# A change to a kernel

A Trainium2 kernel in raw Bass. Each change is traced through the code before it is run; then its result is given, and at the end why.

## The inputs

The reference program's inputs, by name, type and shape:

~~~text
x: float32 [12500, 256]
src: int32 [200000]
dst: int32 [200000]
edge_weight: float32 [200000]
L0_gnn_W1: float32 [256, 256]
L0_gnn_b1: float32 [256]
L0_gnn_W2: float32 [256, 256]
L0_gnn_b2: float32 [256]
L0_ffn_router_w: float32 [8, 256]
L0_ffn_w1: float32 [8, 256, 256]
L0_ffn_b1: float32 [8, 256]
L0_ffn_w2: float32 [8, 256, 256]
L0_ffn_b2: float32 [8, 256]
~~~

## The kernel

This version passes the check below. Parts that the changes do not touch are left out, as marked.

~~~python
from contextlib import ExitStack
import concourse.bass as bass
from concourse import mybir
F32 = mybir.dt.float32
I32 = mybir.dt.int32
U32 = mybir.dt.uint32
ALU = mybir.AluOpType
ACT = mybir.ActivationFunctionType
AX = mybir.AxisListType
P = 128
N, D, NEDGE, NEXP = 12500, 256, 200000, 8
KD = D // P
NB = -(-N // P)
NP = NB * P
LAST = N - (NB - 1) * P
GE = 512
GT = GE // P
R = 4
MR = 5
NI = 98
NG = NI * R
NT = NG * GT
LO, HI = 16, 6
W = LO * HI
GQ = 98
# ... lines 26 to 29 left out
PAD = P
DUMMY = PAD + NP
ACCW = DUMMY + P
DTOP, DNONE = NB + 1, NB
# ... lines 34 to 38 left out
YS = 14
SG = 8
QG = 4
ST = SG * GT
NS = NG // SG
SB = 10
# ... lines 45 to 51 stand in the diff
        return ctx.enter_context(nc.sbuf_tensor(name, shape, dt))
    def pb(name):
        return ctx.enter_context(nc.psum_tensor(name, [P, 512], F32))
    def sem(name):
        return ctx.enter_context(nc.semaphore(name))
# ... lines 57 to 67 stand in the diff
        return wbuf[0:GQ, n * GW:(n + 1) * GW].rearrange("q (c e) -> q c e", c=GC)
    dst_f, src_f, ew_g, rel_g = (edges_at(n) for n in range(4))
    dst_i, src_i = dst_f.bitcast(I32), src_f.bitcast(I32)
    at = [0]
    def behind(words, parts=P):
        v = wbuf[0:parts, at[0]:at[0] + words]
        at[0] += words
        return v
# ... lines 76 to 80 left out
    at[0] = 3 * GW
    winT = behind(GC * W, GQ)
    degT = behind(P, NB)
    mean2, dif, sq = behind(NB), behind(NB), behind(NB)
# ... lines 85 to 90 stand in the diff
    at2 = [0]
    def tile(words):
        v = work[:, at2[0]:at2[0] + words]
        at2[0] += words
        return v
    x2, tok, free, lin = tile(D), tile(D), tile(D), tile(D)
    tokS = [tile(KD * P).rearrange("p (k n) -> p k n", k=KD) for u in range(2)]
    front = [tile(D) for u in range(2)]
# ... lines 99 to 112 stand in the diff
    relT = sb("relT", [P, NT])
    ewT = sb("ewT", [P, NT])
    msg = sb("msg", [P, MR * GT, D])
    sel = sb("sel", [P, R * GT, W])
# ... lines 117 to 129 left out
    xrel = sb("xrel", [P, GT])
    ident = sb("ident", [P, P])
    iota = sb("iota", [P, P])
# ... lines 133 to 135 left out
    gbase = sb("gbase", [GQ, GC])
    gextra = sb("gextra", [GQ, GC])
    gcol = sb("gcol", [GQ, GC])
# ... lines 139 to 145 stand in the diff
    rwT = sb("rwT", [P, KD, NEXP])
    b1_s = sb("b1_s", [P, NEXP, KD])
# ... lines 148 to 157 stand in the diff
    halfi = sb("halfi", [P, 1], I32)
    rs = sb("rs", [P, 1])
# ... lines 160 to 170 left out
    part = [pb(f"part{i}") for i in range(2)]
    psG, psT = pb("psG"), pb("psT")
    psH = [pb(f"psH{i}") for i in range(2)]
    psY = [pb(f"psY{i}") for i in range(2)]
# ... lines 175 to 181 stand in the diff
    ps_tab, ps_h1, ps_y2 = psG[:, D:2 * D], psT[:, 0:D], psT[:, D:2 * D]
    ps_tok, ps_lg = psT[:, 0:D], psT[:, D:D + NEXP]
    held = {e: sem(f"held_{n}") for e, n in ((nc.vector, "dve"), (nc.scalar, "act"), (nc.tensor, "pe"), (nc.sync, "sp"), (nc.gpsimd, "pool"))}
    def hold(eng):
        eng.sem_inc(held[eng], 1)
# ... lines 187 to 192 left out
    s_const = sem("s_const")
    s_spare = sem("s_spare")
    s_wts = sem("s_wts")
    s_experts = sem("s_experts")
    s_chain = sem("s_chain")
# ... lines 198 to 201 left out
    s_edgeC = sem("s_edgeC")
# ... lines 203 to 226 left out
    s_rwt = sem("s_rwt")
    s_x = [sem(f"s_xin{j}") for j in range(NB // XS)]
    s_std = sem("s_std")
# ... lines 230 to 235 stand in the diff
    s_y1out = [sem(f"s_y1out{i}") for i in range(YS)]
    s_msg = [sem(f"s_msg{r}") for r in range(MR)]
    s_sel = sem("s_sel")
    s_part = sem("s_part")
    s_added = sem("s_added")
    s_xfree = [sem(f"s_xfree{l}") for l in range(2)]
    s_xidx = [sem(f"s_xidx{l}") for l in range(2)]
    s_xmsg = [sem(f"s_xmsg{l}") for l in range(2)]
    s_xsel = [sem(f"s_xsel{l}") for l in range(2)]
    s_xpart = [sem(f"s_xpart{l}") for l in range(2)]
# ... lines 246 to 255 left out
    s_y2C = sem("s_y2C")
    s_y2out = sem("s_y2out")
# ... lines 258 to 276 left out
    block = ctx.enter_context(nc.Block())
    def words(eng, ap, n, low, high, why="they were worked out of node numbers below N, within these bounds"):
        _, v = nc.values_load_multi_w_load_instructions(ap, engines=[eng.engine], min_val=low, max_val=high,
                                                        skip_runtime_bounds_check_because=why)
# ... lines 281 to 288 stand in the diff
        return words(eng, tslot[0:1, t, k - 1:k], 1, low, high)[0]
    class Slot:
        def __init__(self, k, u, pair=None, col=None, entry=None, row=None):
            self.k, self.u, self.pair = k, u, (k + u) // 2 if pair is None else pair
            self.col, self.entry, self.row = col, entry, row
    def late(eng, l, body):
        def places(n):
            if isinstance(n, int) and n == 0 and l == 1:
# ... lines 297 to 307 stand in the diff
        elif count > 0:
            eng.wait_ge(s, count)
    def stand(eng, slot):
# ... lines 311 to 317 left out
    def _(sp):
        sp.wait_ge(s_pads, 1)
        for dram, tile, landed in ((dst, dst_i, s_dst), (ew, ew_g, s_ew), (src, src_i, s_src)):
            sp.dma_start(tile[:, 0:FULLC, :], dram[0:FULLC * GQ * GE].rearrange("(c q e) -> q c e", q=GQ, e=GE)).then_inc(landed, 16)
            tail = dram[FULLC * GQ * GE:FULLC * GQ * GE + RESTQ * GE]
            sp.dma_start(tile[0:RESTQ, FULLC, :], tail.rearrange("(q e) -> q e", e=GE)).then_inc(landed, 16)
# ... lines 324 to 331 left out
        def further(l):
            with sp.Fori(0, NG) as g:
                sp.wait_ge(s_xfree[l], g + 1)
                hold(sp)
                sp.dma_start(xidx[:, :], srcT[:, bass.ds(g * GT, GT)]).then_inc(s_xidx[l], 16)
        def store_y2(s):
            sp.wait_ge(s_y2, s.k)
            wait(sp, s_y2out, s.k * 16 - 16)
            stand(sp, s)
            sp.dma_start(ytab[1][bass.ds(s.col - PAD, P), :], yS[s.u][:, :]).then_inc(s_y2out, 16)
        def load_x2(s):
            wait(sp, s_x2, s.k - 2)
            stand(sp, s)
            sp.dma_start(xS[s.u][:, :], x[bass.ds(s.row, P), :]).then_inc(s_xl[s.u], 16)
        def store_out(s):
            sp.wait_ge(s_yadd, s.k * NEXP)
            wait(sp, s_out, s.k * 16 - 16)
            stand(sp, s)
            sp.dma_start(out[bass.ds(s.row, P), :], res[s.u][:, :]).then_inc(s_out, 16)
# ... lines 351 to 366 stand in the diff
                slots[k] = Slot(k, k % 2, row=slot_word(sp, ROW, k))
                load_x2(slots[k])
            if k > 2:
                store_out(slots.pop(k - 2))
        with sp.If(general(sp) > 0):
            further(1)
            late(sp, 1, both)
            sp.wait_ge(s_out, (NI + NB) * 16)
        sp.wait_ge(s_out, NI * 16)
    @block.gpsimd
    def _(pool):
        pool.memset(ident[:, :], 0.0).then_inc(s_const, 1)
        pool.iota(iota[:, :], [[1, P]], base=0, channel_multiplier=0, allow_small_or_imprecise_dtypes=True).then_inc(s_const, 1)
# ... lines 380 to 385 stand in the diff
            pool.wait_ge(s_edgeC, 2 * (((t + 1) * ST - 1) // (GQ * GT)) + 2)
            pool.tensor_tensor(whi[:, h, :, :], whi[:, h, :, :], ewT[:, t * ST:(t + 1) * ST].unsqueeze(2).broadcast_to([P, ST, HI]),
                               ALU.mult).then_inc(s_whi, 1)
            if 2 * SB <= t < 2 * SB + GC:
# ... lines 390 to 395 stand in the diff
                for h in range(2):
                    pool.wait_ge(s_hieq, j * 2 + h + 1)
                    hold(pool)
# ... lines 399 to 401 left out
        for l in range(2):
            if l == 0:
                for k in range(YS):
# ... lines 405 to 420 stand in the diff
                    for j in range(GT):
# ... lines 422 to 428 stand in the diff
        for n, (a, c) in enumerate(turns):
            tile = (relT, ewT, srcT, dstT)[a]
            act.wait_ge(s_edgeT, n + 1)
            act.activation(tile[:, c * GQ * GT:(c + 1) * GQ * GT].rearrange("p (q j) -> p j q", j=GT),
                           (psH[n % 2])[:, 0:GT * GQ].rearrange("p (j q) -> p j q", j=GT), ACT.Copy).then_inc(s_edgeC, 1)
        act.wait_ge(s_gout, 3)
        with nc.allow_non_contiguous_dma(reason="784 words, once"):
            for n, t in enumerate((gmax, gbase, gextra)):
                act.dma_start(gtab[n, :].rearrange("(c q) -> q c", q=GQ), t[:, :]).then_inc(s_grow, 16)
        for l, (w, b) in enumerate(((gw1, gb1), (gw2, gb2))):
            act.dma_start(gw[l][:, :, :], w.rearrange("(k p) n -> p k n", p=P)).then_inc(s_wts, 16)
            act.dma_start(gb[l][:, :], b.rearrange("(o n) -> o n", o=1).broadcast_to([P, D])).then_inc(s_wts, 16)
# ... lines 441 to 443 left out
        act.dma_start(rows, gtab.rearrange("(o t) g -> o t g", o=1)).then_inc(s_gready, 16)
# ... lines 445 to 481 left out
        act.activation(cols[:, 0:OH], cbanks[0][0:W, 0:OH], ACT.Copy).then_inc(s_colsA, 1)
# ... lines 483 to 490 left out
        with nc.allow_non_contiguous_dma(reason="256 words, once"):
            act.dma_start(dtab.rearrange("b p -> p b"), dinv[:, NB - 2:NB]).then_inc(s_dtab, 16)
# ... lines 493 to 500 stand in the diff
                wait(act, s_y2C, s.k - 2)
            stand(act, s)
            act.activation(aggS[:, :, :], accT[:, :, bass.ds(s.col, P)], ACT.Copy).then_inc(s_agg[l], 1)
        def hidden1(s):
            act.wait_ge(s_h1T, s.k)
            wait(act, s_tab, s.k - 1)
            stand(act, s)
            act.activation(h1T[:, :, :], ps_h1.rearrange("p (k n) -> p k n", k=KD), ACT.Copy).then_inc(s_h1C, 1)
        def table2(s):
            act.wait_ge(s_tab, s.k)
            wait(act, s_y2out, (s.k - 2) * 16)
            wait(act, s_y2T, s.k - 2)
            stand(act, s)
            act.activation(yS[s.u][:, :], ps_tab, ACT.Copy).then_inc(s_y2, 1)
        def back(s, taken):
            act.wait_ge(s_y2T, s.k)
            act.wait_ge(s_agg[0], taken)
            stand(act, s)
            act.activation(accT[:, :, bass.ds(s.col, P)], ps_y2.rearrange("p (k n) -> p k n", k=KD), ACT.Copy).then_inc(s_y2C, 1)
# ... lines 520 to 530 left out
        def gelu(s, e):
            act.wait_ge(s_h, (s.k - 1) * NEXP + e + 1)
            wait(act, s_y, (s.k - 1) * NEXP + e - 1)
# ... lines 534 to 546 left out
            for e in range(NEXP):
                gelu(s, e)
# ... lines 549 to 568 stand in the diff
        for k in range(1, NI + 2):
            s = Slot(k, k % 2, col=slot_word(act, C2, k)) if k <= NI else None
            if last:
# ... lines 572 to 578 stand in the diff
                    gelu(last, e)
            if s:
# ... lines 581 to 590 left out
    def _(pe):
        pe.sem_inc(s_degmm, 2)
        pe.wait_ge(s_const, 3)
# ... lines 594 to 615 left out
        def node_columns(c):
            pe.wait_ge(s_winC, c + 1)
            pe.wait_ge(s_onehot, c + 1)
            for u in range(2):
                to = min(OC, (u + 1) * OH)
# ... lines 621 to 625 left out
        for t in range(NS):
# ... lines 627 to 629 left out
            for u in range(SG // QG):
                at_col = (t % SB * (SG // QG) + u) * QG * HI
                for k in range(GT):
                    lo4, hi4 = u * QG * GT + k * QG, slice(u * QG * GT + k, (u + 1) * QG * GT, GT)
                    m = pe.matmul(wbanks[t // SB][0:QG * LO, at_col:at_col + QG * HI],
# ... lines 635 to 640 stand in the diff
                pe.wait_ge(s_wts, 6 * 16)
                for k in range(KD):
                    pe.transpose(psT[:, k * NEXP:(k + 1) * NEXP], rw_s[:, k * P:(k + 1) * P], ident[0:NEXP, 0:NEXP])
                pe.transpose(psT[:, 32:32 + NEXP * KD], b1_r, ident[0:NEXP * KD, 0:NEXP * KD]).then_inc(s_rwt, 1)
# ... lines 645 to 649 left out
        pe.wait_ge(s_rwt, 3)
# ... lines 651 to 683 left out
        def sums(l, s):
# ... lines 685 to 741 left out
        def project(s, e):
            pe.wait_ge(s_gelu, (s.k - 1) * NEXP + e + 1)
            wait(pe, s_yadd, (s.k - 1) * NEXP + e - 1)
# ... lines 745 to 748 left out
        def products(slot, tile0, sel0):
            for h in range(KD):
                for j in range(GT):
                    m = pe.matmul(slot[:, h * W:(h + 1) * W], msg[:, tile0 + j, h * P:(h + 1) * P], sel[:, sel0 + j, :],
# ... lines 753 to 761 stand in the diff
            if l == 1:
# ... lines 763 to 777 stand in the diff
            turn_h1(s)
            table2(s)
            turn_y2(s)
        def late1(s):
# ... lines 782 to 784 left out
            for e in range(NEXP):
                hidden(s, e)
# ... lines 787 to 805 stand in the diff
        turn_y2(s)
# ... lines 807 to 820 stand in the diff
                group(1, R * i)
            if last:
# ... lines 823 to 858 left out
    def _(v):
        n_chain = [0]
        def link(ins):
            n_chain[0] += 1
            ins.then_inc(s_chain, 1)
            v.wait_ge(s_chain, n_chain[0])
        v.memset(dst_i[:, FULLC, :], N - 1)
        v.memset(src_i[:, FULLC, :], 0)
        v.memset(ew_g[:, FULLC, :], 0.0)
        v.memset(xblock(NB - 1), 0.0)
# ... lines 869 to 875 stand in the diff
        v.wait_ge(s_dst, 48)
        link(v.tensor_copy(dst_f, dst_i))
# ... lines 878 to 882 left out
        for c in range(GC):
            v.tensor_scalar(rel_g[:, c, :], dst_f[:, c, :], gbase[:, c:c + 1], None, ALU.subtract).then_inc(s_rel, 1)
        v.wait_ge(s_src, 48)
        v.tensor_copy(src_f, src_i).then_inc(s_srcf, 1)
        def digits(numbers, low, tiles=slice(0, NT), by_number=False):
            link(v.tensor_copy(hi_i[:, tiles], numbers[:, tiles]))
            to, frm = lo_i[:, tiles], hi_i[:, tiles]
            if by_number:
                to = to.rearrange("p (s k r) -> p s k r", k=GT, r=QG)
# ... lines 892 to 899 left out
        def ends():
# ... lines 901 to 910 left out
            v.sem_inc(s_gout, 3)
        def tables():
            v.wait_ge(s_gready, 16)
# ... lines 914 to 947 stand in the diff
        def statistics(i):
            v.wait_ge(s_x[2 * i // XS], XS * 16)
# ... lines 950 to 952 left out
        for t in range(NS):
            h = t % 2
            if (t + 1) * ST > have:
                v.wait_ge(s_edgeC, 2 * chunks + 1)
# ... lines 957 to 960 left out
            wait(v, s_wmm, t - 1)
# ... lines 962 to 969 left out
            if 3 * SB <= t < 3 * SB + GC:
                c = t - 3 * SB
                v.wait_ge(s_iota, c + 1)
                v.tensor_scalar(onehot[0:GQ, c, :], onehot[0:GQ, c, :], gcol[:, c:c + 1], None, ALU.is_equal).then_inc(s_onehot, 1)
# ... lines 974 to 985 left out
        v.wait_ge(s_square, NH)
        v.tensor_scalar(mean2[:, 1:NB:2], minus_mean, -2.0, None, ALU.mult)
# ... lines 988 to 998 stand in the diff
        with v.If(general(v) > 0):
            links_before = n_chain[0]
            digits(dstT, P.bit_length() - 1)
            v.sem_inc(s_digits, 1)
# ... lines 1003 to 1008 left out
        with v.Else():
            v.sem_inc(s_chain, n_chain[0] - links_before)
        link(v.tensor_scalar(degT, degs, 1.0, None, ALU.add))
        v.sem_inc(s_degT, 1)
# ... lines 1013 to 1018 left out
        v.sem_inc(s_dinv, 1)
        link(v.tensor_tensor(lnsc_f, lnscale, dinv[:, 0:NB], ALU.mult))
        link(v.scalar_tensor_tensor(lnbi_f, mean2, -0.5, lnsc_f, ALU.mult, ALU.mult))
        v.sem_inc(s_y1C, XS)
        for b in range(NB):
            wait(v, s_y1out[b % YS], b // YS * 16)
            wait(v, s_y1T, b - YS + 1)
# ... lines 1026 to 1032 stand in the diff
                                    ewT[:, g * GT + j:g * GT + j + 1], ALU.is_equal, ALU.mult)
            t.then_inc(s_sel, 1)
        def add(q, base):
# ... lines 1036 to 1067 stand in the diff
            def __init__(self, s):
                self.s, self.at, self.n = s, (s.k - 1) * CH, 0
            def __call__(self, ins):
                self.n += 1
                ins.then_inc(s_ln, 1)
                v.wait_ge(s_ln, self.at + self.n)
                stand(v, self.s)
            def end(self):
                assert self.n < CH
                v.sem_inc(s_ln, CH - self.n)
        def linear(l, s):
            v.wait_ge(s_lin[l], s.k)
            stand(v, s)
            v.scalar_tensor_tensor((lin, x2)[l][:, :], ps_lin, dinv[:, bass.ds(s.entry, 1)], gb[l][:, :], ALU.mult, ALU.add)\
                .then_inc(s_linD[l], 1)
        def hidden1(s):
            v.wait_ge(s_linD[0], s.k)
            wait(v, s_h1T, s.k - 1)
            stand(v, s)
            v.tensor_scalar(h1[:, :], lin[:, :], 0.0, dinv[:, bass.ds(s.entry, 1)], ALU.max, ALU.mult).then_inc(s_h1, 1)
# ... lines 1088 to 1168 left out
                share(s, e, NEXP)
        v.wait_ge(s_wts, 6 * 16)
# ... lines 1171 to 1208 stand in the diff
                    v.wait_ge(s_b2, NEXP * 16)
                for e in range(4):
# ... lines 1211 to 1260 left out
def kernel(**inputs):
# ... lines 1262 to 1266 left out
    for name in _INS:
        a = np.ascontiguousarray(inputs[name])
        arrays[f"in_{name}"] = a
        args.append(nc.dram_tensor(f"in_{name}", a.shape, mybir.dt.from_np(a.dtype), kind="ExternalInput").ap())
# ... lines 1271 to 1274 left out
~~~

## The check

Each version is built for the chip and then run in the instruction-level simulator with its race detector on. The run must end, and the outputs must be finite and agree with the reference within bounds. A version can fail by a data race, a semaphore race, a deadlock, NaN or inf, wrong values, a read of memory that it has not written, or a refusal by the build. The simulator fills memory that was never written with NaN and refuses most reads of bytes that still belong to an earlier tile.

## Change 1, to the kernel above

~~~diff
--- before.py
+++ after.py
@@ -45,7 +45,35 @@
 LOW = (W - LO) // LO
 OC = NP // LO + LOW
 OH = -(-OC // 2)
+DENSE = (27,)
+PH = len(DENSE)
+GD = sum(DENSE)
+ND = GD * GT
+FIRST = [sum(DENSE[:p]) for p in range(PH + 1)]
+WT = 4
+DW = 65
+KW = WT * NB
+TB = 6
+PER = [R - 1] * GD + [R] * (NI - GD)
+CUM = [sum(PER[:i]) for i in range(NI + 1)]
+NG1 = CUM[NI]
+NS1 = 98
+NSL = max(NS1, NI)
+RATE = 3
+assert NG1 == NG - GD and GD < NI and ND <= D and KW <= 512 and NS1 >= NI and GD <= GQ
 assert NB % 2 == 0 and NG * GE >= NEDGE and FULLC == GC - 1 and R * GT == 16 and NI == NB == YS * (NI // YS) == 2 * NS and NG == NS * SG == GQ * QG and QG == GC
+def dense_places():
+    tile_at, block_at, sum_at, n = [], [], [], R
+    for groups in DENSE:
+        tile_at += range(n, n + groups * GT)
+        n += groups * GT + 1
+        block_at += [n + b // RATE for b in range(NB)]
+        n = block_at[-1] + 1
+        sum_at.append(n)
+        n += 3
+    return tile_at, block_at, sum_at
+TILE_AT, BLOCK_AT, SUM_AT = dense_places()
+assert SUM_AT[-1] < NG1 - R
 def build(nc, x, src, dst, ew, gw1, gb1, gw2, gb2, rw, ew1, eb1, ew2, eb2, out):
     ctx = ExitStack()
     def sb(name, shape, dt=F32):
@@ -57,11 +85,12 @@
     ytab = [nc.dram_tensor(f"ytab{l}", [NP + l * P, D], F32).ap() for l in range(2)]
     gtab = nc.dram_tensor("gtab", [3, NG], F32).ap()
     dtab = nc.dram_tensor("dtab", [2, P], F32).ap()
+    ptab = nc.dram_tensor("ptab", [1, 1], F32).ap()
     accbuf = sb("accbuf", [P, KD * ACCW])
     accT = accbuf[:, :].rearrange("p (k n) -> p k n", k=KD)
-    spare = [accbuf[0:1, 0:P], accbuf[0:1, PAD + NP:PAD + NP + 2 * P], accbuf[0:1, KD * ACCW - P:KD * ACCW]]
-    ready, valid = spare[0][:, 0:NI], spare[2][:, 0:NI]
-    cmax, cmax_i = spare[1][:, 0:NI], spare[1][:, P:P + NI].bitcast(I32)
+    first_edge, final_edge = accT[:, 0, 0:PAD], accT[:, 1, 0:PAD]
+    valid = accbuf[0:1, PAD + NP:PAD + NP + 2 * P][:, 0:2 * NSL].rearrange("o (l s) -> o l s", l=2)
+    small = accbuf[0:1, KD * ACCW - P:KD * ACCW]
     wbuf = sb("wbuf", [P, 2 * NEXP * KD * D])
     GW = GC * GE
     def edges_at(n):
@@ -85,6 +114,12 @@
     lnscale, lnbias, lnsc_f, lnbi_f = behind(NB), behind(NB), dif, sq
     zeros = behind(3 * W)
     assert at[0] <= 4 * GW and GC * OC <= GC * 2 * OH
+    mat = wbuf[:, 0:(DW + WT - 1) * NB]
+    at[0] = (DW + WT - 1) * NB
+    key_s = [behind(KW) for u in range(2)]
+    low_s = [behind(P) for u in range(2)]
+    iota_k = behind(KW)
+    assert at[0] <= 4 * GW
     w1_s = wbuf[:, 0:NEXP * KD * D].rearrange("p (e k n) -> p e k n", e=NEXP, k=KD)
     w2_s = wbuf[:, NEXP * KD * D:].rearrange("p (e k n) -> p e k n", e=NEXP, k=KD)
     work = sb("work", [P, 11 * D])
@@ -99,14 +134,17 @@
     hS = tile(2 * KD * P).rearrange("p (u k n) -> p u k n", u=2, k=KD)
     aggS = tile(KD * P).rearrange("p (k n) -> p k n", k=KD)
     assert at2[0] == 11 * D
+    hS2 = work[:, 8 * D:10 * D]
+    rows_in = [front[0], front[1], hS2[:, 0:D], hS2[:, D:2 * D], x2, work[:, 5 * D:6 * D]]
+    assert len(rows_in) == TB
     at2[0] = 0
     def row(words):
         return tile(words)[0:1, :]
     rows = row(3 * NG).rearrange("o (t g) -> o t g", t=3)
     ones_row = row(NG)
     xcum = row(NG + 1)
-    taken = row(NI + 1)
-    slotf = row(5 * NI).rearrange("o (t s) -> o t s", t=5)
+    taken = row(2 * (NSL + 1)).rearrange("o (l s) -> o l s", l=2)
+    slotf = row(5 * NSL).rearrange("o (t s) -> o t s", t=5)
     plain = row(1)
     assert at2[0] <= 11 * D
     srcT = sb("srcT", [P, NT], I32)
@@ -139,7 +177,10 @@
     tbase = sb("tbase", [1, NG], I32)
     textra = sb("textra", [1, NG + 1], I32)
     tgeneral = sb("tgeneral", [1, 1], I32)
-    tslot = sb("tslot", [1, 5, NI], I32)
+    tslot = sb("tslot", [1, 5, NSL], I32)
+    tmat = sb("tmat", [1, ND], I32)
+    tcol = sb("tcol", [1, PH], I32)
+    is_plain = sb("is_plain", [P, 1])
     dinv = sb("dinv", [P, NB + 2])
     gw = [sb(f"gw{l}", [P, KD, D]) for l in range(2)]
     gb = [sb(f"gb{l}", [P, D]) for l in range(2)]
@@ -148,10 +189,12 @@
     b2_s = [*(gw[l][:, k, :] for l in range(2) for k in range(KD)), gb[0], lin, free, sb("b2_last", [P, D])]
     xS = [sb(f"xS{u}", [P, D]) for u in range(2)]
     yS = xS
+    past = xS[0][:, 0:ND]
     unread = [t.rearrange("p (k n) -> p k n", k=KD) for t in (xS[1][:, :], b2_s[-1][:, :])]
     h1, h1T = tok, tokS[0]
     res = [sb(f"res{u}", [P, D]) for u in range(2)]
     rw_s, b1_r = res[0][0:NEXP, :], res[1][0:NEXP * KD, 0:P]
+    low_t, key_t = res[0][:, 0:ND], res[1][:, 0:ND]
     st1 = sb("st1", [P, 6])
     mv1 = sb("mv1", [P, 2])
     var1 = sb("var1", [P, 1])
@@ -175,7 +218,8 @@
     y1banks = [*part, psG, *psH, *psY]
     wbanks, cbanks = [*part, psG, *psY], part
     degs, degsT = psT[0:NB, LOW * LO:LOW * LO + P], psT[:, 3 * W:3 * W + NB]
-    wide = [*part, *psH, *psY]
+    wide = [*part, *psH]
+    ps_first, ps_final = psT[:, 64:64 + ND], psT[:, D:D + ND]
     def sums_of(l, n):
         return wide[n % len(wide)] if l == 0 else part[n % 2]
     ps_lin = psG[:, 0:D]
@@ -230,6 +274,17 @@
     s_var = sem("s_var")
     s_dinv = sem("s_dinv")
     s_dtab = sem("s_dtab")
+    s_edges = sem("s_edges")
+    s_ends = sem("s_ends")
+    s_past = sem("s_past")
+    s_iotak = sem("s_iotak")
+    s_plain = sem("s_plain")
+    s_hot = sem("s_hot")
+    s_outer = sem("s_outer")
+    s_mat = sem("s_mat")
+    s_rowsin = [sem(f"s_rowsin{r}") for r in range(TB)]
+    s_block = sem("s_block")
+    s_dense = sem("s_dense")
     s_y1 = sem("s_y1")
     s_y1T = sem("s_y1T")
     s_y1C = sem("s_y1C")
@@ -281,8 +336,8 @@
         return v[0:n]
     def general(eng):
         return words(eng, tgeneral[0:1, 0:1], 1, 0, 1)[0]
-    def bases_at(eng, at_row):
-        return words(eng, tbase[0:1, bass.ds(at_row * R, R)], R, PAD - (W - LO), DUMMY - LO)
+    def bases_at(eng, group, n):
+        return words(eng, tbase[0:1, group:group + n], n, PAD - (W - LO), DUMMY - LO)
     C1, E1, C2, E2, ROW = range(5)
     def slot_word(eng, t, k):
         low, high = {C1: (PAD, DUMMY), E1: (0, NB + 1), C2: (PAD, DUMMY), E2: (0, NB + 1), ROW: (0, N - P)}[t]
@@ -297,11 +352,12 @@
                 return dict(col=PAD + N - P, entry=DTOP, row=N - P)
             c = n * -P + (NB - 1) * P
             return dict(col=c + PAD, entry=n * -1 + (NB - 1), row=c)
+        slots = (NS1, NI)[l]
         for n in range(2):
-            body(Slot(NI + 1 + n, (NI + 1 + n) % 2, **places(n)))
+            body(Slot(slots + 1 + n, (slots + 1 + n) % 2, **places(n)))
         with eng.Fori(1, NB // 2) as j:
             for u in range(2):
-                body(Slot(j * 2 + (NI + 1 + u), (NI + 1 + u) % 2, pair=j + (NI // 2 + 1), **places(j * 2 + u)))
+                body(Slot(j * 2 + (slots + 1 + u), (slots + 1 + u) % 2, pair=j + (NI // 2 + 1), **places(j * 2 + u)))
     def wait(eng, s, count):
         if not isinstance(count, int):
             eng.wait_ge(s, count)
@@ -351,16 +407,29 @@
         def both(s):
             load_x2(s)
             store_out(s)
+        def load_rows(j):
+            wait(sp, s_block, j - TB + 1)
+            b = j % NB
+            sp.dma_start(rows_in[j % TB], ytab[0][b * P:(b + 1) * P, :]).then_inc(s_rowsin[j % TB], 16)
         sp.wait_ge(s_tables, 2)
-        for k in range(1, NI + 1):
+        sp.dma_start(ptab, plain).then_inc(s_plain, 16)
+        sp.wait_ge(s_plain, 16)
+        sp.dma_start(is_plain[:, :], ptab.broadcast_to([P, 1])).then_inc(s_plain, 16)
+        for k in range(YS):
+            sp.wait_ge(s_y1out[k], NB // YS * 16)
+        for k in range(1, NS1 + 1):
+            if k < NI:
+                for j, n in enumerate(BLOCK_AT):
+                    if CUM[k] <= n < CUM[k + 1]:
+                        load_rows(j)
             store_y2(Slot(k, k % 2, col=slot_word(sp, C1, k)))
         with sp.If(general(sp) > 0):
             further(0)
             late(sp, 0, store_y2)
-            sp.wait_ge(s_y2out, (NI + NB) * 16)
-            sp.wait_ge(s_y2C, NI + NB)
-        sp.wait_ge(s_y2out, NI * 16)
-        sp.wait_ge(s_y2C, NI)
+            sp.wait_ge(s_y2out, (NS1 + NB) * 16)
+            sp.wait_ge(s_y2C, NS1 + NB)
+        sp.wait_ge(s_y2out, NS1 * 16)
+        sp.wait_ge(s_y2C, NS1)
         slots = {}
         for k in range(1, NI + 3):
             if k <= NI:
@@ -380,6 +449,9 @@
         pool.wait_ge(s_const, 2)
         pool.affine_select(out=ident[:, :], in_=ident[:, :], compare_op=ALU.not_equal, fill=1.0, base=0,
                            pattern=[[-1, P]], channel_multiplier=1).then_inc(s_const, 1)
+        pool.wait_ge(s_const, 3)
+        pool.tensor_copy(first_edge, ident[:, 0:1].broadcast_to([P, P])).then_inc(s_edges, 1)
+        pool.tensor_copy(final_edge, ident[:, P - 1:P].broadcast_to([P, P])).then_inc(s_edges, 1)
         for t in range(NS):
             h = t % 2
             pool.wait_ge(s_wheq, t + 1)
@@ -390,6 +462,7 @@
                 pool.wait_ge(s_edgeC, NTR)
                 pool.iota(onehot[:, t - 2 * SB, :], [[1, OC]], base=0, channel_multiplier=0,
                           allow_small_or_imprecise_dtypes=True).then_inc(s_iota, 1)
+        pool.iota(iota_k, [[1, KW]], base=0, channel_multiplier=0, allow_small_or_imprecise_dtypes=True).then_inc(s_iotak, 1)
         pool.wait_ge(s_tables, 1)
         with pool.If(general(pool) > 0):
             with pool.Fori(0, NT // (2 * DT)) as j:
@@ -405,16 +478,16 @@
                     pool.wait_ge(s_y1out[k], NB // YS * 16)
                 pool.wait_ge(s_y1T, NB)
             else:
-                pool.wait_ge(s_y2out, NI * 16)
-            for n in range(NG):
-                q, g = l * NG + n, NG - 1 - n
+                pool.wait_ge(s_y2out, NS1 * 16)
+            for n in range((NG1, NG)[l]):
+                q, g = l * NG1 + n, NG - 1 - n
                 r = q % MR
                 wait(pool, s_part, q - MR + 1)
                 for j in range(GT):
                     pool.indirect_dma_start(msg[:, r * GT + j, :], None, ytab[l], bass.IndirectOffsetOnAxis(
                         ap=srcT[:, g * GT + j:g * GT + j + 1].bitcast(U32), axis=0)).then_inc(s_msg[r], 16)
             with pool.If(general(pool) > 0):
-                pool.wait_ge(s_part, (l + 1) * NG)
+                pool.wait_ge(s_part, NG1 + l * NG)
                 with pool.Fori(0, NG) as g:
                     pool.wait_ge(s_xidx[l], g * 16 + 16)
                     hold(pool)
@@ -422,7 +495,7 @@
                         pool.indirect_dma_start(msg[:, j, :], None, ytab[l], bass.IndirectOffsetOnAxis(
                             ap=xidx[:, j:j + 1].bitcast(U32), axis=0)).then_inc(s_xmsg[l], 16)
                 if l == 0:
-                    pool.wait_ge(s_y2out, (NI + NB) * 16)
+                    pool.wait_ge(s_y2out, (NS1 + NB) * 16)
     @block.scalar
     def _(act):
         act.preload_act_table(ACT.Square)
@@ -493,8 +566,6 @@
         act.wait_ge(s_dtab, 16)
         top_rows = dtab.rearrange("b p -> (b p)")[LAST:LAST + P].rearrange("(p o) -> p o", o=1)
         act.dma_start(dinv[:, DTOP:DTOP + 1], top_rows).then_inc(s_dtab, 16)
-        act.dma_start(w1_s, ew1.rearrange("e (k p) n -> p e k n", p=P)).then_inc(s_experts, 16)
-        act.dma_start(w2_s, ew2.rearrange("e (k p) n -> p e k n", p=P)).then_inc(s_experts, 16)
         def sums(l, s):
             wait(act, s_lin[l], s.k - 1)
             if l == 0:
@@ -549,20 +620,24 @@
         act.wait_ge(s_tables, 2)
         act.wait_ge(s_spare, 16)
         s = None
-        for k in range(1, NI + 2):
-            last, s = s, Slot(k, k % 2, col=slot_word(act, C1, k)) if k <= NI else None
+        for k in range(1, NS1 + 2):
+            last, s = s, Slot(k, k % 2, col=slot_word(act, C1, k)) if k <= NS1 else None
             if last:
                 hidden1(last)
                 table2(last)
-            if s:
-                act.wait_ge(s_added, k * R)
+            if k == NI:
+                act.wait_ge(s_dense, PH)
+                act.dma_start(w1_s, ew1.rearrange("e (k p) n -> p e k n", p=P)).then_inc(s_experts, 16)
+                act.dma_start(w2_s, ew2.rearrange("e (k p) n -> p e k n", p=P)).then_inc(s_experts, 16)
+            if s:
+                act.wait_ge(s_added, CUM[min(k, NI)])
                 sums(0, s)
             if last:
-                back(last, min(k, NI))
+                back(last, min(k, NS1))
         with act.If(general(act) > 0):
             act.wait_ge(s_xdone[0], 1)
             late(act, 0, late0)
-        act.wait_ge(s_y2C, NI)
+        act.wait_ge(s_y2C, NS1)
         for e in range(NEXP):
             act.dma_start(b2_s[e][:, :], eb2[e:e + 1, :].broadcast_to([P, D])).then_inc(s_b2, 16)
         last = None
@@ -572,7 +647,7 @@
                 gelu(last, 0)
                 gelu(last, 1)
             if s:
-                act.wait_ge(s_added, NG + k * R)
+                act.wait_ge(s_added, NG1 + k * R)
                 sums(1, s)
             if last:
                 for e in range(2, NEXP - 1):
@@ -635,6 +710,11 @@
                                   wlo[:, h, lo4:lo4 + QG, :].rearrange("p r n -> p (r n)"), whi[:, h, hi4, :],
                                   start=(k == 0), stop=(k == GT - 1))
             m.then_inc(s_wmm, 1)
+            if t == SB:
+                pe.wait_ge(s_edges, 2)
+                pe.wait_ge(s_edgeC, 1)
+                pe.matmul(ps_first, first_edge, relT[:, 0:ND], start=True, stop=True)
+                pe.matmul(ps_final, final_edge, relT[:, 0:ND], start=True, stop=True).then_inc(s_ends, 1)
             if t + 2 < NTR:
                 turn(t + 2)
             if t == 3 * SB:
@@ -753,9 +833,10 @@
                                   start=(j == 0), stop=(j == GT - 1))
             return m
         def group(l, n):
-            q, r = l * NG + n, n % R
+            q = l * NG1 + n
+            r = q % R
             m = q % MR
-            if l == 0 and n % 2 == 0:
+            if l == 0 and n % 2 == 0 and n + 1 < NG1:
                 pe.wait_ge(s_msg[(q + 1) % MR], ((q + 1) // MR + 1) * (16 * GT))
             pe.wait_ge(s_msg[m], (q // MR + 1) * (16 * GT))
             pe.wait_ge(s_sel, q + 1)
@@ -763,15 +844,25 @@
                 pe.wait_ge(s_added, q - 1)
             products(sums_of(l, n), m * GT, r * GT).then_inc(s_part, 1)
         def further(l):
-            with pe.Fori(0, NG) as g:
+            def windows(x0, x1):
+                with pe.Fori(x0, x1) as n:
+                    pe.wait_ge(s_xsel[l], n + 1)
+                    hold(pe)
+                    products(part[0], 0, 0).then_inc(s_xpart[l], 1)
+            whole = GD if l == 0 else 0
+            if whole:
+                with pe.Fori(0, whole) as g:
+                    x0, x1 = words(pe, textra[0:1, bass.ds(g, 2)], 2, 0, NG * (NP // W + 1), why=None)
+                    pe.wait_ge(s_xmsg[l], g * (16 * GT) + 16 * GT)
+                    hold(pe)
+                    windows(x0 + g, x1 + g + 1)
+                    hold(pe)
+            with pe.Fori(whole, NG) as g:
                 x0, x1 = words(pe, textra[0:1, bass.ds(g, 2)], 2, 0, NG * (NP // W + 1), why=None)
                 pe.wait_ge(s_xmsg[l], g * (16 * GT) + 16 * GT)
                 hold(pe)
                 with pe.If(x1 > x0):
-                    with pe.Fori(x0, x1) as n:
-                        pe.wait_ge(s_xsel[l], n + 1)
-                        hold(pe)
-                        products(part[0], 0, 0).then_inc(s_xpart[l], 1)
+                    windows(x0 + whole, x1 + whole)
                 hold(pe)
         def late0(s):
             sums(0, s)
@@ -787,19 +878,40 @@
                 if e:
                     project(s, e - 1)
             project(s, NEXP - 1)
+        def outer(b):
+            pe.wait_ge(s_hot, b + 1)
+            wait(pe, s_mat, b - 1)
+            pe.matmul(psY[b % 2][:, 0:KW], low_s[b % 2], key_s[b % 2], start=True, stop=True).then_inc(s_outer, 1)
+        def dense(j):
+            p, b = divmod(j, NB)
+            if b == 0:
+                pe.wait_ge(s_mat, FIRST[p + 1] * GT)
+            pe.wait_ge(s_rowsin[j % TB], (j // TB + 1) * 16)
+            for k in range(KD):
+                m = pe.matmul(psY[k][:, 0:DW], rows_in[j % TB][:, k * P:(k + 1) * P], mat[:, b:b + (DW - 1) * NB + 1:NB],
+                              start=b == 0, stop=b == NB - 1)
+            m.then_inc(s_block, 1)
+        def group1(n):
+            group(0, n)
+            for b, at_n in enumerate(TILE_AT):
+                if at_n == n:
+                    outer(b)
+            for j, at_n in enumerate(BLOCK_AT):
+                if at_n == n:
+                    dense(j)
         s = None
-        for i in range(NI + 1):
+        for i in range(NS1 + 1):
             last, s = s, Slot(i, i % 2) if i else None
             if i < NI:
-                group(0, R * i)
-                group(0, R * i + 1)
+                group1(CUM[i])
+                group1(CUM[i] + 1)
             if s:
                 sums(0, s)
             if last:
                 turn_y2(last)
             if i < NI:
-                group(0, R * i + 2)
-                group(0, R * i + 3)
+                for n in range(CUM[i] + 2, CUM[i + 1]):
+                    group1(n)
             if s:
                 turn_h1(s)
                 table2(s)
@@ -807,14 +919,15 @@
         with pe.If(general(pe) > 0):
             further(0)
             late(pe, 0, late0)
-            pe.wait_ge(s_y2C, NI + NB)
-        pe.wait_ge(s_y2C, NI)
-        pe.wait_ge(s_experts, 32)
+            pe.wait_ge(s_y2C, NS1 + NB)
+        pe.wait_ge(s_y2C, NS1)
         last = None
         for i in range(NI + 2):
             s = Slot(i, i % 2) if 0 < i <= NI else None
             g = i < NI
             if last:
+                if last.k == 1:
+                    pe.wait_ge(s_experts, 32)
                 hidden(last, 0)
                 hidden(last, 1)
             if g:
@@ -869,7 +982,7 @@
         v.memset(xS[0][:, :], 0.0).then_inc(s_pads, 1)
         v.memset(ones_row, 1.0)
         v.memset(dinv[:, NB:NB + 2], 0.0)
-        v.memset(taken[0:1, 0:1], 0.0)
+        v.memset(taken[0:1, :, 0:1], 0.0)
         v.memset(xcum[0:1, 0:1], 0.0)
         for l in range(2):
             v.sem_inc(s_xfree[l], 1)
@@ -914,34 +1027,65 @@
             link(v.tensor_tensor_scan(xcum[0:1, 1:NG + 1], ones_row[0:1, :], rows[0:1, 2, :], 0.0, ALU.mult, ALU.add))
             link(v.tensor_copy(textra[:, :], xcum[:, :]))
             link(v.tensor_scalar(tbase[:, :], rows[0:1, 1, :], float(PAD), None, ALU.add))
-            link(v.tensor_reduce(ready[0:1, :], rows[0:1, 0, :].rearrange("o (i r) -> o i r", r=R), axis=AX.X, op=ALU.max))
-            link(v.tensor_tensor_scan(cmax[0:1, :], ones_row[0:1, 0:NI], ready[0:1, :], 0.0, ALU.mult, ALU.max))
-            link(v.tensor_copy(cmax_i, cmax))
-            link(v.tensor_scalar(cmax_i, cmax_i, P.bit_length() - 1, None, ALU.arith_shift_right))
-            link(v.tensor_copy(cmax, cmax_i))
-            v.memset(ready[0:1, NI - 1:NI], float(NB))
-            link(v.tensor_scalar(ready[0:1, 0:NI - 1], cmax[0:1, NI - 2::-1], -1.0, float(NB - 1), ALU.mult, ALU.add))
-            link(v.tensor_tensor_scan(taken[0:1, 1:NI + 1], ones_row[0:1, 0:NI], ready[0:1, :], 0.0, ALU.add, ALU.min))
+            v.wait_ge(s_ends, 1)
+            v.wait_ge(s_rwt, 3)
+            v.wait_ge(s_spare, 16)
+            v.tensor_tensor(past, relT[:, 0:ND], ps_first, ALU.subtract).then_inc(s_past, 1)
+            d0 = rows[0:1, 2, 0:ND]
+            link(v.tensor_tensor(d0.rearrange("o (g j) -> o g j", j=GT), relT[0:1, 0:ND].rearrange("o (g j) -> o g j", j=GT),
+                                 rows[0:1, 1, 0:GD].unsqueeze(2).broadcast_to([1, GD, GT]), ALU.add))
+            begins, fits = small[:, 0:PH], small[:, PH:2 * PH + 1]
+            for p in range(PH):
+                v.tensor_copy(begins[:, p:p + 1], d0[:, FIRST[p] * GT:FIRST[p] * GT + 1])
+            link(v.tensor_tensor(rows[0:1, 1, 0:ND], ps_final[0:1, :], relT[0:1, 0:ND], ALU.subtract))
+            link(v.tensor_reduce(fits[:, PH:PH + 1], rows[0:1, 1, 0:ND], axis=AX.X, op=ALU.max))
+            link(v.tensor_scalar(fits[:, PH:PH + 1], fits[:, PH:PH + 1], float(WT - 1), None, ALU.is_le))
+            for p in range(PH):
+                tiles = slice(FIRST[p] * GT, FIRST[p + 1] * GT)
+                v.tensor_scalar(d0[:, tiles], d0[:, tiles], begins[:, p:p + 1], 0.0, ALU.subtract, ALU.max)
+                link(v.tensor_tensor(fits[:, p:p + 1], rows[0:1, 0, FIRST[p + 1] - 1:FIRST[p + 1]], begins[:, p:p + 1], ALU.subtract))
+            link(v.tensor_scalar(fits[:, 0:PH], fits[:, 0:PH], float(DW - 1), None, ALU.is_le))
+            link(v.tensor_scalar(tmat[:, :], d0, float(DW - 1), float(NB), ALU.min, ALU.mult))
+            link(v.tensor_scalar(tcol[:, :], begins, float(PAD), None, ALU.add))
+            top_dst, block = rows[0:1, 2, :], rows[0:1, 0, 0:2 * NSL].rearrange("o (l s) -> o l s", l=2)
+            block_i = rows[0:1, 1, 0:2 * NSL].rearrange("o (l s) -> o l s", l=2).bitcast(I32)
+            link(v.tensor_tensor_scan(top_dst, ones_row[0:1, :], rows[0:1, 0, :], 0.0, ALU.mult, ALU.max))
+            link(v.memset(block, 0.0))
+            three, four = NG - 1 - PER[0], NG - 1 - CUM[GD + 1]
+            v.tensor_copy(block[:, 0, 0:GD], top_dst[:, three - (GD - 1) * PER[0]:three + 1:PER[0]][:, ::-1])
+            v.tensor_copy(block[:, 0, GD:NI - 1], top_dst[:, four - (NI - 2 - GD) * R:four + 1:R][:, ::-1])
+            link(v.tensor_copy(block[:, 1, 0:NI - 1], top_dst[:, R - 1:NG - R:R][:, ::-1]))
+            link(v.tensor_copy(block_i, block))
+            link(v.tensor_scalar(block_i, block_i, P.bit_length() - 1, None, ALU.arith_shift_right))
+            link(v.tensor_copy(block, block_i))
+            link(v.tensor_scalar(block, block, -1.0, float(NB - 1), ALU.mult, ALU.add))
+            link(v.memset(block[:, :, NI - 1:NSL], float(NB)))
+            for l in range(2):
+                link(v.tensor_tensor_scan(taken[0:1, l, 1:NSL + 1], ones_row[0:1, 0:NSL], block[0:1, l, :], 0.0, ALU.add, ALU.min))
             link(v.tensor_scalar(plain, xcum[0:1, NG:NG + 1], 0.0, None, ALU.is_equal))
-            link(v.tensor_scalar(valid[0:1, 0:1], taken[0:1, NI:NI + 1], float(NB), None, ALU.is_equal))
-            link(v.tensor_tensor(plain, plain, valid[0:1, 0:1], ALU.mult))
+            link(v.tensor_reduce(fits[:, 0:1], fits, axis=AX.X, op=ALU.min))
+            link(v.tensor_tensor(plain, plain, fits[:, 0:1], ALU.mult))
+            for l, slots_of in enumerate((NS1, NI)):
+                link(v.tensor_scalar(fits[:, 0:1], taken[0:1, l, slots_of:slots_of + 1], float(NB), None, ALU.is_equal))
+                link(v.tensor_tensor(plain, plain, fits[:, 0:1], ALU.mult))
             link(v.tensor_scalar(tgeneral[:, :], plain, -1.0, 1.0, ALU.mult, ALU.add))
             v.sem_inc(s_tables, 1)
         def slots():
             link(v.tensor_scalar(taken, taken, plain, None, ALU.mult))
-            first, after = taken[0:1, 0:NI], taken[0:1, 1:NI + 1]
+            first, after = taken[0:1, :, 0:NSL], taken[0:1, :, 1:NSL + 1]
             link(v.tensor_tensor(valid, after, first, ALU.subtract))
-            link(v.tensor_scalar(slotf[0:1, E1, :], first, 1.0, None, ALU.add))
-            link(v.tensor_tensor(slotf[0:1, E1, :], slotf[0:1, E1, :], valid, ALU.mult))
+            first1, first2 = first[:, 0, :], first[:, 1, :]
+            link(v.tensor_scalar(slotf[0:1, E1, :], first1, 1.0, None, ALU.add))
+            link(v.tensor_tensor(slotf[0:1, E1, :], slotf[0:1, E1, :], valid[:, 0, :], ALU.mult))
             link(v.tensor_scalar(slotf[0:1, C1, :], slotf[0:1, E1, :], -float(P), float(DUMMY), ALU.mult, ALU.add))
             link(v.tensor_scalar(slotf[0:1, E1, :], slotf[0:1, E1, :], -1.0, float(NB), ALU.mult, ALU.add))
-            link(v.tensor_scalar(slotf[0:1, ROW, :], first, -float(P), float(NP - P), ALU.mult, ALU.add))
+            link(v.tensor_scalar(slotf[0:1, ROW, :], first2, -float(P), float(NP - P), ALU.mult, ALU.add))
             link(v.tensor_scalar(slotf[0:1, ROW, :], slotf[0:1, ROW, :], float(N - P), None, ALU.min))
             link(v.tensor_scalar(slotf[0:1, C2, :], slotf[0:1, ROW, :], float(PAD - DUMMY), None, ALU.add))
-            link(v.tensor_tensor(slotf[0:1, C2, :], slotf[0:1, C2, :], valid, ALU.mult))
+            link(v.tensor_tensor(slotf[0:1, C2, :], slotf[0:1, C2, :], valid[:, 1, :], ALU.mult))
             link(v.tensor_scalar(slotf[0:1, C2, :], slotf[0:1, C2, :], float(DUMMY), None, ALU.add))
-            link(v.tensor_scalar(slotf[0:1, E2, :], first, 0.0, float(DTOP - NB + 1), ALU.is_equal, ALU.mult))
-            link(v.tensor_tensor(slotf[0:1, E2, :], slotf[0:1, E2, :], first, ALU.subtract))
+            link(v.tensor_scalar(slotf[0:1, E2, :], first2, 0.0, float(DTOP - NB + 1), ALU.is_equal, ALU.mult))
+            link(v.tensor_tensor(slotf[0:1, E2, :], slotf[0:1, E2, :], first2, ALU.subtract))
             link(v.tensor_scalar(slotf[0:1, E2, :], slotf[0:1, E2, :], float(NB - 1), None, ALU.add))
             link(v.tensor_copy(tslot[:, :, :], slotf))
             v.sem_inc(s_tables, 1)
@@ -988,11 +1132,11 @@
         link(v.tensor_scalar(lnscale[:, 1:NB:2], square_sum, 1.0 / D, EPS, ALU.mult, ALU.add))
         v.sem_inc(s_var, 1)
         tables()
+        slots()
         v.wait_ge(s_cols, 1)
         v.tensor_copy(cols[:, OH:OC], cbanks[1][0:W, 0:OC - OH]).then_inc(s_colsD, 1)
         v.wait_ge(s_std, 1)
         link(v.reciprocal(lnscale, lnscale))
-        slots()
         link(v.memset(accT[:, :, 0:PAD], 0.0))
         link(v.memset(accT[:, :, DUMMY:ACCW], 0.0))
         v.wait_ge(s_deg, 1)
@@ -1026,7 +1170,7 @@
             v.tensor_scalar(y1[:, b % YS, :].rearrange("p (k n) -> p k n", k=KD), xblock(b), lnsc_f[:, b:b + 1], lnbi_f[:, b:b + 1],
                             ALU.mult, ALU.add).then_inc(s_y1, 1)
         def selection(q):
-            g, r = NG - 1 - q % NG, q % R
+            g, r = NG - 1 - (q if q < NG1 else q - NG1), q % R
             wait(v, s_part, q - R + 1)
             for j in range(GT):
                 t = v.tensor_scalar(sel[:, r * GT + j, :], iota[:, 0:W], relT[:, g * GT + j:g * GT + j + 1],
@@ -1036,32 +1180,47 @@
             v.wait_ge(s_part, q + 1)
             wait(v, s_added, q)
             to = accT[:, :, bass.ds(base, W)]
-            v.tensor_tensor(to, to, sums_of(q // NG, q % NG)[:, 0:KD * W].rearrange("p (k w) -> p k w", k=KD), ALU.add).then_inc(s_added, 1)
+            sums = sums_of(0, q) if q < NG1 else sums_of(1, q - NG1)
+            v.tensor_tensor(to, to, sums[:, 0:KD * W].rearrange("p (k w) -> p k w", k=KD), ALU.add).then_inc(s_added, 1)
         def further(l):
-            with v.Fori(0, NG) as g:
+            def windows(g, base, x0, x1):
+                with v.Fori(x0, x1) as n:
+                    v.tensor_scalar(xrel[:, :], xrel[:, :], float(W), None, ALU.add)
+                    v.drain()
+                    for j in range(GT):
+                        v.tensor_scalar(sel[:, j, :], iota[:, 0:W], xrel[:, j:j + 1], ewT[:, bass.ds(g * GT + j, 1)],
+                                        ALU.is_equal, ALU.mult)
+                    v.drain()
+                    v.sem_inc(s_xsel[l], 1)
+                    v.wait_ge(s_xpart[l], n + 1)
+                    hold(v)
+                    at_col = v.snap(base - (n - x0) * W).with_bounds(min_val=0, max_val=DUMMY - LO)
+                    to = accT[:, :, bass.ds(at_col, W)]
+                    v.tensor_tensor(to, to, part[0][:, 0:KD * W].rearrange("p (k w) -> p k w", k=KD), ALU.add)
+                    v.drain()
+            def begin(g):
                 x0, x1 = words(v, textra[0:1, bass.ds(g, 2)], 2, 0, NG * (NP // W + 1), why=None)
-                base = words(v, tbase[0:1, bass.ds(g, 1)], 1, PAD - (W - LO), DUMMY - LO)[0]
-                v.tensor_copy(xrel[:, :], relT[:, bass.ds(g * GT, GT)])
-                v.drain()
-                with v.If(x1 > x0):
-                    with v.Fori(x0, x1) as n:
-                        v.tensor_scalar(xrel[:, :], xrel[:, :], float(W), None, ALU.add)
-                        v.drain()
-                        for j in range(GT):
-                            v.tensor_scalar(sel[:, j, :], iota[:, 0:W], xrel[:, j:j + 1], ewT[:, bass.ds(g * GT + j, 1)],
-                                            ALU.is_equal, ALU.mult)
-                        v.drain()
-                        v.sem_inc(s_xsel[l], 1)
-                        v.wait_ge(s_xpart[l], n + 1)
-                        hold(v)
-                        at_col = v.snap(base - (n - x0 + 1) * W).with_bounds(min_val=0, max_val=DUMMY - W)
-                        to = accT[:, :, bass.ds(at_col, W)]
-                        v.tensor_tensor(to, to, part[0][:, 0:KD * W].rearrange("p (k w) -> p k w", k=KD), ALU.add)
-                        v.drain()
+                return words(v, tbase[0:1, bass.ds(g, 1)], 1, PAD - (W - LO), DUMMY - LO)[0], x0, x1
+            def end(g):
                 hold(v)
                 v.wait_ge(s_xmsg[l], g * (16 * GT) + 16 * GT)
                 hold(v)
                 v.sem_inc(s_xfree[l], 1)
+            whole = GD if l == 0 else 0
+            if whole:
+                with v.Fori(0, whole) as g:
+                    base, x0, x1 = begin(g)
+                    v.tensor_scalar(xrel[:, :], relT[:, bass.ds(g * GT, GT)], float(W), None, ALU.subtract)
+                    v.drain()
+                    windows(g, base, x0 + g, x1 + g + 1)
+                    end(g)
+            with v.Fori(whole, NG) as g:
+                base, x0, x1 = begin(g)
+                v.tensor_copy(xrel[:, :], relT[:, bass.ds(g * GT, GT)])
+                v.drain()
+                with v.If(x1 > x0):
+                    windows(g, base - W, x0 + whole, x1 + whole)
+                end(g)
             v.drain()
             v.sem_inc(s_xdone[l], 1)
         class Chain:
@@ -1171,38 +1330,76 @@
         v.wait_ge(s_y1C, NB // 2 + XS)
         for r in range(R):
             selection(r)
+        v.wait_ge(s_past, 1)
+        link(v.tensor_scalar(low_t.bitcast(I32), srcT[:, 0:ND], P - 1, None, ALU.bitwise_and))
+        link(v.tensor_copy(low_t, low_t.bitcast(I32)))
+        link(v.tensor_scalar(key_t.bitcast(I32), srcT[:, 0:ND], P.bit_length() - 1, None, ALU.arith_shift_right))
+        link(v.tensor_copy(key_t, key_t.bitcast(I32)))
+        link(v.scalar_tensor_tensor(key_t, past, float(NB), key_t, ALU.mult, ALU.add))
+        v.wait_ge(s_iotak, 1)
+        v.wait_ge(s_plain, 32)
+        link(v.memset(mat, 0.0))
+        def hot(b):
+            wait(v, s_outer, b - 1)
+            v.tensor_scalar(low_s[b % 2], iota[:, :], low_t[:, b:b + 1], None, ALU.is_equal)
+            v.tensor_scalar(key_s[b % 2], iota_k, key_t[:, b:b + 1], ewT[:, b:b + 1], ALU.is_equal, ALU.mult).then_inc(s_hot, 1)
+        def to_matrix(b, place):
+            v.wait_ge(s_outer, b + 1)
+            wait(v, s_mat, b)
+            to = mat[:, bass.ds(place, KW)]
+            v.tensor_tensor(to, to, psY[b % 2][:, 0:KW], ALU.add).then_inc(s_mat, 1)
+        def dense_sums(p, column):
+            v.wait_ge(s_block, (p + 1) * NB)
+            for k in range(KD):
+                to = accT[:, k, bass.ds(column, DW)]
+                t = v.scalar_tensor_tensor(to, psY[k][:, 0:DW], is_plain[:, 0:1], to, ALU.mult, ALU.add)
+            t.then_inc(s_dense, 1)
+            if p + 1 < PH:
+                link(v.memset(mat, 0.0))
         for i in range(NI):
             s = Slot(i, i % 2, entry=slot_word(v, E1, i)) if i else None
-            bases = bases_at(v, NI - 1 - i)
-            for r in range(R):
-                q = i * R + r
-                add(q, bases[R - 1 - r])
-                if q + R < NG:
+            bases = bases_at(v, NG - CUM[i + 1], PER[i])
+            built = [b for b, n in enumerate(TILE_AT) if CUM[i] <= n + 1 < CUM[i + 1]]
+            places = words(v, tmat[0:1, built[0]:built[-1] + 1], len(built), 0, (DW - 1) * NB) if built else []
+            for r in range(PER[i]):
+                q = CUM[i] + r
+                add(q, bases[PER[i] - 1 - r])
+                if q + R < NG1:
                     selection(q + R)
                 if s and r == 1:
                     linear(0, s)
                     hidden1(s)
-        s = Slot(NI, NI % 2, entry=slot_word(v, E1, NI))
-        linear(0, s)
-        hidden1(s)
+                for b, n in enumerate(TILE_AT):
+                    if n + 1 == q:
+                        to_matrix(b, places[b - built[0]])
+                for p, n in enumerate(SUM_AT):
+                    if n == q:
+                        dense_sums(p, words(v, tcol[0:1, p:p + 1], 1, PAD, DUMMY)[0])
+                for b, n in enumerate(TILE_AT):
+                    if n - 1 == q:
+                        hot(b)
+        for k in range(NI, NS1 + 1):
+            s = Slot(k, k % 2, entry=slot_word(v, E1, k))
+            linear(0, s)
+            hidden1(s)
         with v.If(general(v) > 0):
             further(0)
             late(v, 0, late0)
-            v.wait_ge(s_y2C, NI + NB)
+            v.wait_ge(s_y2C, NS1 + NB)
         for r in range(R):
-            selection(NG + r)
-        v.wait_ge(s_y2C, NI)
+            selection(NG1 + r)
+        v.wait_ge(s_y2C, NS1)
         v.wait_ge(s_dtab, 32)
         last = None
         for i in range(NI + 2):
             s = Slot(i, i % 2, entry=slot_word(v, E2, i)) if 0 < i <= NI else None
-            bases = bases_at(v, NI - 1 - i) if i < NI else None
+            bases = bases_at(v, NG - (i + 1) * R, R) if i < NI else None
             then = Chain(s) if s else None
             def turn(r):
                 if bases:
-                    q = NG + i * R + r
+                    q = NG1 + i * R + r
                     add(q, bases[R - 1 - r])
-                    if q + R < 2 * NG:
+                    if q + R < NG1 + NG:
                         selection(q + R)
             if last:
                 if last.k == 1:
~~~

### Trace

1. Hunks in order.
- Constants: GD=27, ND=108, KW=392, DW=65, NG1=365, TILE_AT=4..111, BLOCK_AT=113..145, SUM_AT=[146].
- `ptab` is new; `first_edge`, `final_edge`, `valid`, `small` lie in the `accbuf` pads.
- `mat`, `key_s`, `low_s`, `iota_k` lie in `wbuf`; `rows_in` in `work`; `taken` is doubled.
- New `tmat`, `tcol`, `is_plain`; `past`=`xS[0]`; `low_t`, `key_t`=`res`.
- `wide` drops `psY`; `ps_first`, `ps_final` lie in `psT`; 16 new semaphores.
- `bases_at` becomes static; `late` counts are renamed (NS1=NI=98).
- SP: `plain` broadcast, `load_rows`. Pool: edge masks, `iota_k`, NG1 gathers.
- ACT: expert loads move to k=98.
- PE: two end matmuls, `outer`, `dense`, split `further`.
- DVE: new `tables`, earlier `slots`, `hot`, `to_matrix`, `dense_sums`, split `further`.

2. `wbuf` in words. `mat` is 0..6664, `key_s` 6664..7448, `low_s` 7448..7704, `iota_k` 7704..8096, within 8192. `iota_k` covers `rel_g` and `w2_s` among printed names (`zeros` ends at 7434). Pool writes it after `pool.wait_ge(s_edgeC, NTR)`, when every turn is copied. `key_s` covers `lnsc_f`, `lnscale`, `zeros`; `hot(0)` follows linked DVE work and `v.wait_ge(s_deg, 1)`. The aliases of lines 76 to 80 are left out. The largest `place` is 64·98=6272, and 6272+392=6664 fits exactly.

3. Expert loads over `wbuf`. Could they overwrite `mat` too early? `act.wait_ge(s_dense, PH)` precedes them, and `dense_sums` waits `s_block` 98, so all PE reads are finished. The removed `pe.wait_ge(s_experts, 32)` returns at `last.k == 1`, before the first `hidden`.

4. `accbuf` pads. `valid` spans 196 words from DUMMY, so its last 68 words fall on `final_edge`, partition 0. `slots()` writes it after `v.wait_ge(s_ends, 1)`, which follows the PE read. The pad memsets come after `slots()`, each linked. PE waits `s_edges` 2 before reading the masks, and Pool waits `s_const` 3 before reading `ident`.

5. `work`. Row words: 1176+392+393+198+490+1=2650, within 2816. `plain` sits at word 2649, inside `aggS` (2560..2816). Does ACT's first `sums` overwrite it while SP's DMA reads it? ACT waits `s_added` CUM[1]=3, and every `add` follows `v.wait_ge(s_plain, 32)`. `rows_in` loads follow `sp.wait_ge(s_tables, 2)` and avoid `tok`, `lin`, `tokS[0]`, `aggS`. `past` is written after `s_spare` 16 and read before the adds that gate `table2`.

6. `psT`. `ps_first` is columns 64..172 and `ps_final` 256..364; the router transposes use 0..16 and 32..48. The Trainium skill, "PSUM — Partial Sum Buffer", says a starting matmul clears bits, not data, so both results survive. DVE reads them after `s_ends` 1 and `s_rwt` 3. `degs` (80..208) and `degsT` (288..386) overlap them; `s_colsD` rises only after `tables()`. The PE lines after `pe.wait_ge(s_rwt, 3)` are left out, so this question stays open.

7. `tables` arithmetic. `d0` overwrites `rows[2]` after the linked scan; `rows[1]` is overwritten after `tbase` and `d0` are linked. `three`=388 gives 310..388 step 3, 27 values for `0:GD`. CUM[28]=85, `four`=306 gives 30..306 step 4, 70 values for `27:97`. Layer 2 gives 3..387, 97 values. Slot 1 has groups 391..389 added and reads 388; slot 97 has CUM=361 added and reads 30. `fits` has both words written before its min.

8. Four banks in `wide`. Group n writes bank n%4, last read by `add(n-4)`. PE waits `s_sel` n+1, raised by `selection(n)`, which DVE runs directly after `add(n-4)`. The same skill page calls the VectorE queue strict FIFO; the order rests on that, with no slack left. At the layer change, `add(364)` reads `part[0]`, and the `s_added` wait of `group(1, 0)` reaches only 364. `pe.wait_ge(s_y2C, NS1)` closes it, because ACT waited `s_added` 365 at k=98.

9. `hot`, `outer`, `to_matrix`. b=0: `hot` at q=3, `outer` after group 4 waits `s_hot` 1, `to_matrix` at q=5 waits `s_outer` 1. b=50: `hot` at q=53 waits `s_outer` 49, so `outer(48)` has released slot 0; `outer(50)` waits `s_mat` 49, raised by `to_matrix(48)` at q=53. b=107: `to_matrix` at q=112 brings `s_mat` to 108, the value `dense(0)` waits for after group 113. A cycle through `linear` at r=1? It needs PE `sums(0, i)`, behind the `outer` at CUM[i]+1, whose `hot` and `to_matrix` sit at r=0. No cycle forms.

10. `load_rows` and `dense`. CUM[35]=113, so SP at k=35 loads j=0..11 after `store_y2(34)`, which needs only PE's iteration 34. j=6 waits `s_block` 1, given after group 113. CUM[43]=145 brings j=96, 97. Each slot has its own semaphore with one DMA in flight. `ytab[0]` reads follow the `s_y1out` waits. The moving slice holds 65 columns, highest index 6369; each k accumulates in its own bank. `dense_sums` at q=146 waits `s_block` 98, reached after group 145.

11. Values. The mask `ident[:, 0:1]` broadcast gives row 0 of `relT` on all partitions, so `past` is the destination offset within a tile. Key plus place equals (destination − begin)·98 + source block, matching the stride-98 read. `dense_sums` runs at group 245 and slots reach the lowest block only near k=98, after `s_added` counts raised later on DVE. If the data do not fit, `is_plain` is 0 and multiplies finite sums.

12. General path. Both engines run n from x0+g to x1+g+1 for g<27, then offset by 27, so counts join at g=27. `xrel` starts at rel−W and gains W, giving rel at column `base`. For g≥27, `base - W` reproduces the old column. The upper bound DUMMY−16+96 stays under ACCW=DUMMY+128. Gather, selection and PE slots all use q=l·365+n, and `n + 1 < NG1` avoids a wait at n=364 for a gather of the next layer.

13. Legality and space. Pool touches SBUF only; each new DVE instruction has at most one PSUM input; matmul outputs of 108, 392 and 65 columns fit a bank. On a builder check of the one-word broadcast `ptab.broadcast_to([P, 1])`, the Trainium skill does not say. Printed SBUF tensors: 102400+32768+11264+18816+20480+6144+12288+5100=209260 bytes, plus under 1 KiB of small tensors, against about 212992. Growth is about 440 bytes; lines 117 to 129 are left out, so the total cannot be closed.

14. Weighing. No printed line gives a certain fault. The possible ones, by order met: a build refusal (space, semaphores, the broadcast DMA), then a `psT` conflict with unprinted PE lines, then the four-bank reuse. The riskiest new access is DVE's read of `ps_first`, closed on the printed side by `v.wait_ge(s_ends, 1)` and `v.wait_ge(s_rwt, 3)`. The forecast is a pass.

Verdict before the run: it passes the check (chance of passing: 57 in 100).

### Result

The version passed the check. It also gave the right result on a Trainium2 chip.

## Why change 1 passed

A near version failed with a data race:

~~~text
RaceCondition: Single-core race (core 0)
WRITE(work) without proper synchronization with prior op WRITE(work) which is DVE instruction #227, but this WRITE is only synchronized with DVE instructions through #226.
Prior Instruction I-41984 : DVE Memset wait:S[s_chain]>=51 out=[dt.float32@work_set:[[2816, 1], [1, 196]]] mode=Const constant=0 
Current Instruction I-41985 : DVE TensorCopy out=[dt.float32@work_set:[[2816, 1], [1, 27]]] in=[dt.float32@work_set+1172:[[2816, 1], [-3, 27]]] 
~~~

From that version to this one:

~~~diff
--- before.py
+++ after.py
@@ -1051,5 +1051,5 @@
             block_i = rows[0:1, 1, 0:2 * NSL].rearrange("o (l s) -> o l s", l=2).bitcast(I32)
             link(v.tensor_tensor_scan(top_dst, ones_row[0:1, :], rows[0:1, 0, :], 0.0, ALU.mult, ALU.max))
-            v.memset(block, 0.0)
+            link(v.memset(block, 0.0))
             three, four = NG - 1 - PER[0], NG - 1 - CUM[GD + 1]
             v.tensor_copy(block[:, 0, 0:GD], top_dst[:, three - (GD - 1) * PER[0]:three + 1:PER[0]][:, ::-1])
~~~

The tightest place is the new `tables()`, where DVE rewrites the same words of `work` several times in a row. The message names one such pair. The prior Memset of 196 words is `v.memset(block, 0.0)`, since 2·NSL=196. The current TensorCopy of 27 words, reading from 1172 with step −3, is the copy into `block[:, 0, 0:GD]`: `rows[2]` starts at 784 and `three`=388. Both write the first 27 words of `work`.

The rule comes from the message: a second DVE write to the bytes of an earlier DVE write needs a wait or an explicit drain between them, even on one engine. In the near version the last wait covered DVE instructions only through #226, and the memset was #227. `link(v.memset(block, 0.0))` raises `s_chain` on the memset and waits for it before the copy. The two unlinked copies that follow write disjoint columns, and the third copy is linked before `block` is read.

The Trainium skill, "VectorE: DVE Perf Modes", measures stale data for a same-engine read after a write and gives no measurement for two writes, so the message is stricter than the page. The near version on the chip: not run. The old unlinked memset of `ready` shared no word with the next write.

The trace in hindsight. One figure is false: step 13 puts the small printed tensors under 1 KiB, but they come to 1080 bytes a partition, `dinv` at 400 and `tmat` at 432 among them; its open conclusion stands. Steps 7 to 10 carried the forecast, and their counts recompute. Step 7 checked the overwrites of `rows[1]` and `rows[2]` but passed over the memset of `block` and the copy after it, the pair that failed in the near version; step 14 named the read of `ps_first` as the riskiest access instead. Steps 2, 6 and 13 rested on left-out lines, and step 8 on queue order. The result settles the doubts on space, semaphores and the `ptab` broadcast, which the build accepted. For these inputs the race detector also found nothing in `psT` or in the four banks of `wide`.

To carry over. When a raw Bass change adds a DVE chain over shared scratch words, list each instruction that lacks `link` and test whether the next ones read or write any of its bytes. A DVE memset followed by a partial DVE overwrite needs the wait or an explicit drain as well, by the race detector's rule.
